# A change to a kernel

A Trainium2 kernel in raw Bass. Each change is traced through the code before it is run; then its result is given, and at the end why.

## The inputs

The reference program's inputs, by name, type and shape:

~~~text
x: float32 [3125, 128]
src: int32 [53125]
dst: int32 [53125]
edge_type_8: int32 [53125]
L0_gnn_W1: float32 [8, 128, 128]
L0_gnn_root1: float32 [128, 128]
L0_gnn_b1: float32 [128]
L0_gnn_W2: float32 [8, 128, 128]
L0_gnn_root2: float32 [128, 128]
L0_gnn_b2: float32 [128]
L0_gnn_W3: float32 [8, 128, 128]
L0_gnn_root3: float32 [128, 128]
L0_gnn_b3: float32 [128]
L1_gnn_W1: float32 [128, 128]
L1_gnn_b1: float32 [128]
L1_gnn_W2: float32 [128, 128]
L1_gnn_b2: float32 [128]
L1_gnn_gamma: float32 [128]
L1_gnn_beta: float32 [128]
~~~

## The kernel

This version passes the check below. Parts that the changes do not touch are left out, as marked.

~~~python
from contextlib import ExitStack
import concourse.bass as bass
from concourse import mybir
ALU = mybir.AluOpType
ACT = mybir.ActivationFunctionType
F32 = mybir.dt.float32
BF16 = mybir.dt.bfloat16
I32 = mybir.dt.int32
I16 = mybir.dt.int16
U8 = mybir.dt.uint8
AXIS_X = mybir.AxisListType.X
ds = bass.ds
P = 128
REL = 8
PARTS = 3
LAYERS = 4
GIN = LAYERS - 1
LAST_REL = GIN - 1
# ... lines 19 to 23 left out
SPAN = 64
# ... lines 25 to 31 left out
CHUNK = 16
# ... lines 33 to 35 left out
EARLY_SUMS = (4, 4, 4, 4, 4, 3, 1, 1)
LATE_SUMS = (4, 4, 4, 4, 3, 2, 1, 1, 1, 1)
SUM_BLOCKS = (EARLY_SUMS, EARLY_SUMS, LATE_SUMS, LATE_SUMS)
BANKS = 2
H_BANKS = 3
A_BANKS = 3
REACH = 12
HOTS = 6
# ... lines 44 to 50 stand in the diff
FILLS = 4
REGS = 16
FORE = 48
FORE_RING = 12
FORE_PACE = 2
FORE_SPAN = 48
FORE_LEAD = 18
KEY_BANK = 64
# ... lines 59 to 64 left out
def plan(nodes, edges):
    tiles, blocks = cdiv(edges, P), cdiv(nodes, P)
    per_block = cdiv(edges, nodes)
    assert (blocks - 1) * per_block < tiles <= blocks * per_block
    assert tiles % CHUNK == 0 and edges == per_block * nodes
    assert all(sum(groups) == blocks for groups in SUM_BLOCKS)
    return tiles, blocks, per_block
def gnn_kernel(nc, x, src_t, dst_t, type_t, limits, w_rel, root_w, bias_w,
               gin_w1, gin_b1, gin_w2, gin_b2, gamma, beta, out, tables, recip_rows, EDGES):
    N, D = x.shape
    TILES, BLOCKS, DEG = plan(N, EDGES)
    LAST = BLOCKS - 1
    FULL = LAST * P
# ... lines 78 to 84 left out
    assert REL * (PAD_NODE + 1) < 2 ** 15
# ... lines 86 to 89 left out
    assert all(P * t // DEG - FORE_LEAD >= s for t, s in enumerate(fore_start))
# ... lines 91 to 93 left out
    SUMS = [len(groups) for groups in SUM_BLOCKS]
    SUMS_TO = [sum(SUMS[:L]) for L in range(LAYERS + 1)]
    span_of = [[(sum(groups[:k]), sum(groups[:k + 1])) for k in range(len(groups))] for groups in SUM_BLOCKS]
    sums_with = [[k for k in range(len(groups)) for _ in range(groups[k])] for groups in SUM_BLOCKS]
    def pieces(L, t):
        s, found = start_of[t], []
        for k, (b0, b1) in enumerate(span_of[L]):
            lo, hi = max(s, P * b0), min(s + SPAN, P * b1)
            if lo < hi:
                found.append((k, lo - P * b0, lo - s, hi - lo))
        return found
    tiles_of = [[[t for t in range(TILES) if any(p[0] == k for p in pieces(L, t))] for k in range(SUMS[L])]
                for L in range(LAYERS)]
    first = [[tiles[0] for tiles in layer] for layer in tiles_of]
    last = [[tiles[-1] for tiles in layer] for layer in tiles_of]
    assert all(pieces(L, last[L][k])[0][0] == k and len(pieces(L, last[L][k])) == 2
               for L in range(LAYERS) for k in range(SUMS[L] - 1))
    assert TILES % BATCH == 0 and TILES % REGS == 0 and all(last[L][SUMS[L] - 1] == TILES - 1 for L in range(LAYERS))
    def turn_of(L, b, half):
        k = sums_with[L][b]
        pace = 3 if k < SUMS[L] - LATE_GROUPS else 1
        return last[L][k] + 3 + pace * (2 * (b - span_of[L][k][0]) + half)
# ... lines 116 to 120 left out
    CHUNKS_OUT = [(WIDE * q, min(WIDE * (q + 1), N)) for q in range(cdiv(N, WIDE))]
    FULL_OUT = H_BANKS + A_BANKS
    TAIL_OUT = N - WIDE * FULL_OUT
    assert len(CHUNKS_OUT) == FULL_OUT + 1 and NA % 4 == 0
    dense_at, after = {}, 0
    for b in range(BLOCKS):
        for part in range(PARTS):
            after = max(after, last[LAST_REL][sums_with[LAST_REL][b]]
                        + DENSE_AFTER[SUM_BLOCKS[LAST_REL][sums_with[LAST_REL][b]] - 1])
            dense_at[b, part] = after
            after += DENSE_STEP
    assert FORE % BATCH == 0
    def key_pieces(t):
        s, found = fore_start[t], []
        for j in range(KEY_BANKS):
            lo, hi = max(s, KEY_BANK * j), min(s + FORE_SPAN, KEY_BANK * (j + 1))
            if lo < hi:
                found.append((j, REL * (lo - KEY_BANK * j), REL * (lo - s), REL * (hi - lo)))
        return found
    KEY_BANKS = cdiv(fore_start[FORE - 1] + FORE_SPAN, KEY_BANK)
    key_tiles = [[t for t in range(FORE) if any(p[0] == j for p in key_pieces(t))] for j in range(KEY_BANKS)]
    assert KEY_BANK * KEY_BANKS <= P * SUM_BLOCKS[0][0] and FORE < first[0][1]
# ... lines 143 to 146 left out
    for j in range(0, KEY_BANKS, 2):
        at = head_order.index(("fore", key_tiles[min(j + 1, KEY_BANKS - 1)][-1])) + 3
        head_order.insert(min(at, len(head_order)), ("banks", j))
    assert HEAD < last[0][0] and HEAD - FORE < SELS
    key_rows = nc.dram_tensor("key_rows", (1, HALO + COLS * P), I16, kind="Internal").ap()
    h_tables = [nc.dram_tensor(f"h_table{l}", (NP * REL, D), F32, kind="Internal").ap() for l in range(GIN)]
# ... lines 153 to 155 left out
    assert LATE_TILES < BATCH and 2 * LATE_BLOCKS >= 2 and P * LATE_TILES < DEG * KEY_BANK
    x0_table = nc.dram_tensor("x0_table", (NP, D), F32, kind="Internal").ap()
    xr_table = nc.dram_tensor("xr_table", (NP, D), F32, kind="Internal").ap()
    with ExitStack() as ctx:
        def sb(name, shape, dt=F32):
            return ctx.enter_context(nc.sbuf_tensor(name, shape, dt))
        def sem(name):
            return ctx.enter_context(nc.semaphore(name))
        x_rows = sb("x_rows", [P, BLOCKS, D])
        xT = sb("xT", [P, NP])
        rows = sb("rows", [P, SLOTS, D])
        sel = sb("sel", [P, SELS, SPAN])
        sel_all = sel[:].rearrange("p a k -> p (a k)")
        w_all = sb("w_all", [P, GIN, REL + 1, D])
        w_gin = sb("w_gin", [P, 2, D])
        vecs = sb("vecs", [P, 8])
        stage = sb("stage", [P, STAGES, REL * D])
# ... lines 173 to 179 left out
        ident = wide[:, 0:P]
# ... lines 181 to 190 left out
        bn = sb("bn", [P, max(SUMS), 6])
        agg_s = sb("agg_s", [P, 2, 4 * P])
        hid = sb("hid", [P, 2, 4 * P])
        key_sums = hid
# ... lines 195 to 211 left out
        xr_rows = shared(BLOCKS * D).rearrange("p (b f) -> p b f", f=D)
        iota_i = shared(EARLY + NP).bitcast(I32)
        all_sums = shared(NP)
        fore_rows = shared(FORE * D).rearrange("p (a f) -> p a f", f=D)
# ... lines 216 to 218 left out
        assert taken[-1] <= OWN + BLOCKS * NA // 4
# ... lines 220 to 222 left out
        assert taken[7] - taken[6] == EARLY + NP and taken[8] - taken[6] >= FORE_RING * KEYS
        y_rows = xr_rows
        scratch = sb("scratch", [P, BLOCKS * PARTS * D // 2])
# ... lines 226 to 230 left out
        xp = scratch[:].bitcast(BF16).rearrange("p (b a f) -> p b a f", a=PARTS, f=D)
# ... lines 232 to 237 left out
        more_stage = scratch[:, CHUNK_KEYS + 2 * HALO:CHUNK_KEYS + 2 * HALO + MORE_STAGES * REL * D].rearrange("p (a k) -> p a k", a=MORE_STAGES)
        assert CHUNK_KEYS + 2 * HALO + MORE_STAGES * REL * D <= BLOCKS * PARTS * D // 2
# ... lines 240 to 242 left out
        assert room + 2 * LATE_KEYS <= BLOCKS * PARTS * D // 2 and HOTS * (HOT + P) // 2 + 2 * HOT <= CHUNK_KEYS + 2 * HALO
        key_turn = agg_s[:, 0, 0:2 * P].bitcast(I16).rearrange("p (q k) -> p q k", k=P)
        match = agg_s[:].rearrange("p a k -> p (a k)").bitcast(BF16).rearrange("p (a k) -> p a k", a=BATCH)
        xr_ring = agg_s[:].rearrange("p a (b f) -> p (a b) f", f=D)
# ... lines 247 to 250 left out
        assert 2 * SPARE <= 2 * D * ((GIN - 1) * (REL + 1) + REL)
# ... lines 252 to 263 left out
        ps_agg = [bank(f"ps_agg{n}") for n in range(BANKS)]
        ps_h = [bank(f"ps_h{n}") for n in range(H_BANKS)]
        ps_a = [bank(f"ps_a{n}") for n in range(A_BANKS)]
        ps_out = ps_h + ps_a + [ps_agg[(SUMS_TO[GIN] - 2) % BANKS]]
# ... lines 268 to 286 left out
        s_diff = sem("s_diff")
        s_code = sem("s_code")
        s_clear = sem("s_clear")
        s_base_i = sem("s_base_i")
        s_apart = sem("s_apart")
        s_hot = sem("s_hot")
# ... lines 293 to 298 stand in the diff
        s_p2 = sem("s_p2")
        s_fill = sem("s_fill")
        s_dense = sem("s_dense")
        s_tail = sem("s_tail")
        s_out = sem("s_out")
        s_agg = sem("s_agg")
# ... lines 305 to 337 left out
        s_hturn = sem("s_hturn")
# ... lines 339 to 342 left out
        s_x1 = sem("s_x1")
        s_xr = sem("s_xr")
        s_keep = sem("s_keep")
        s_xr_out = sem("s_xr_out")
        s_w1 = sem("s_w1")
        s_hid = sem("s_hid")
        s_w2 = sem("s_w2")
# ... lines 350 to 367 left out
        def nodes_of(b):
            return P if b < LAST else ND_LAST
        def wait_sums(eng, L, k, fast):
            if fast and k == SUMS[L] - 1:
                eng.wait_ge(s_mm, (TILES * (L + 1) - FORE) // BATCH)
            elif fast:
# ... lines 374 to 383 stand in the diff
                eng.wait_ge(s_close, earlier + 1)
        def sums_of(L, k):
            return ps_agg[(SUMS_TO[L] + k) % BANKS][:, 0:P * SUM_BLOCKS[L][k]]
        def nodes_in(L, k):
            return slice(P * span_of[L][k][0], P * span_of[L][k][1])
        def half_bank(L, b, half):
# ... lines 390 to 394 left out
        def turn_x(pe, g):
# ... lines 396 to 399 left out
            for b in range(b0, b1):
                mm = nc.tensor.transpose(ps_agg[g % 2][:, P * (b - b0):P * (b - b0) + P], xn0[:, b, :], ident[:])
            mm.then_inc(s_xturn, 1)
        def transform(pe, L, b, half):
            if half == 0:
# ... lines 405 to 407 left out
                elif b == span_of[L - 1][sums_with[L - 1][b]][0]:
                    if b == 0 and L == 1:
                        pe.wait_ge(s_wr, 16 * (GIN - 1))
                    pe.wait_ge(s_close, SUMS_TO[L - 1] + sums_with[L - 1][b] + 1)
            earlier = 2 * table_of(L, b) + half - H_BANKS
            if earlier >= 0:
                pe.wait_ge((s_evA, s_evD)[earlier % 2], earlier // 2 + 1)
# ... lines 415 to 422 stand in the diff
            else:
                b0, b1 = span_of[L][k]
                pe.wait_ge(s_xr, k + 1)
                nc.tensor.matmul(psum, xr_rows[:, b0, :], wide[:, 0:P * (b1 - b0)], start=True, stop=False)
                for b in range(b0 + 1, b1):
                    nc.tensor.matmul(psum[:, P * (b - b0):P * (b - b0) + P], xr_rows[:, b, :], ident[:],
                                     start=False, stop=False)
        def sum_tile(pe, L, t):
            G = TILES * L + t
            if G % BATCH == 0:
                pe.wait_ge(s_sel, (G - FORE) // BATCH + 1)
# ... lines 434 to 440 stand in the diff
                if t == last[L][k] and k < SUMS[L] - 1:
                    mm.then_inc(s_sums, 1)
            if t % BATCH == BATCH - 1:
                mm.then_inc(s_mm, 1)
        def fore_tile(pe, t):
            for j, at, in_window, width in key_pieces(t):
# ... lines 447 to 452 left out
            for j, at, in_window, width in key_pieces(t):
                mm = nc.tensor.matmul(ps_a[j % A_BANKS][:, at:at + width], fore_rows[:, t, :],
                                      fore_sel[:, t % FORE_RING, in_window:in_window + width], start=False,
                                      stop=(t == key_tiles[j][-1]))
            mm.then_inc(s_fore, 1)
        def key_banks(pe, j):
# ... lines 459 to 461 left out
            for r in range(REL):
                mm = nc.tensor.matmul(sums_of(0, 0)[:, KEY_BANK * j:KEY_BANK * (j + banks)], w_all[:, 0, r, :],
                                      by_relation[:, :, r], start=False, stop=False)
            mm.then_inc(s_key_used, 1)
        def late_pairs(pe, t):
            pe.wait_ge(s_late_made, t + 2)
            for n in range(LATE_BLOCKS):
                mm = nc.tensor.matmul(ps_a[n][:], late_from[:, t % 2, P * n:P * n + P], late_to[:, t % 2, :],
                                      start=(t == 0), stop=(t == LATE_TILES - 1))
            mm.then_inc(s_late_used, 1)
        def late_sums(pe, L):
# ... lines 473 to 475 left out
            for n, b in enumerate(late_blocks):
                count, slot = nodes_of(b), slot_of[table_of(L, b)]
                by_relation = late_edges[0:count, n, :].rearrange("p (n r) -> p n r", r=REL)
                for r in range(REL):
                    mm = nc.tensor.matmul(sums_of(L, 0)[:, 0:KEY_BANK], stage[0:count, slot, D * r:D * r + D],
                                          by_relation[:, :, r], start=False, stop=False)
            mm.then_inc(s_late_sums, 1)
        def turn_back(pe, k):
            pe.wait_ge(s_close, SUMS_TO[LAST_REL] + k + 1)
# ... lines 485 to 490 stand in the diff
            if a >= A_BANKS:
                pe.wait_ge(s_add, a - A_BANKS + 1)
            nc.tensor.matmul(ps_a[a % A_BANKS][:, 0:HOT], low[:, a % HOTS, :], hot[:, a % HOTS, :],
                             start=True, stop=True).then_inc(s_step, 1)
        def fill_of(b):
            return fills[b % FILLS]
        def wait_dense(pe, b, part):
            k = sums_with[LAST_REL][b]
            if part == 0:
                pe.wait_ge(s_fill, b + 1)
            pe.wait_ge((s_p0, s_p1, s_p2)[part], k + 1)
        def dense(pe, b, part):
            wait_dense(pe, b, part)
            if b == 0 and part == 0:
                pe.wait_ge(s_evA, BLOCKS * GIN)
                pe.wait_ge(s_evD, BLOCKS * GIN)
                pe.wait_ge(s_add, TILES)
            for q in range(FULL_OUT):
                mm = nc.tensor.matmul(ps_out[q][:], xp[:, b, part, :], fill_of(b)[:, WIDE * q:WIDE * q + WIDE],
                                      start=(b == 0 and part == 0), stop=False)
            if part == PARTS - 1:
                mm.then_inc(s_dense, 1)
        def dense_tail(pe, b):
            if b == 0:
                pe.wait_ge(s_x1, SUMS[LAST_REL] - 1)
                pe.wait_ge(s_tail, 1)
            pe.wait_ge(s_p2, sums_with[LAST_REL][b] + 1)
            for part in range(PARTS):
                mm = nc.tensor.matmul(ps_out[FULL_OUT][:, 0:TAIL_OUT], xp[:, b, part, :], fill_tail[:, b, :],
                                      start=(b == 0 and part == 0), stop=(b == LAST and part == PARTS - 1))
            if b == LAST:
                mm.then_inc(s_out, 1)
        def dense_last(pe, q):
            for part in range(PARTS):
                if q == 0:
                    wait_dense(pe, LAST, part)
# ... lines 527 to 540 stand in the diff
            pe.wait_ge(s_close, SUMS_TO[GIN] + k + 1)
            if k >= 1:
                pe.wait_ge(s_hid, k)
            W = P * SUM_BLOCKS[GIN][k]
            nc.tensor.matmul(ps_h[0][:, 0:W], w_gin[:, 0, :], agg_s[:, k % 2, 0:W],
                             start=True, stop=True).then_inc(s_w1, 1)
        def gin_second(pe, k):
            pe.wait_ge(s_hid, k + 1)
            if k >= 1:
                pe.wait_ge(s_z, k)
            W = P * SUM_BLOCKS[GIN][k]
            nc.tensor.matmul(ps_h[1][:, 0:W], w_gin[:, 1, :], hid[:, k % 2, 0:W],
                             start=True, stop=True).then_inc(s_w2, 1)
        def scalar_sd(act, g):
            b0, b1 = x_groups[g]
            act.wait_ge(s_mv, g + 1)
            nc.scalar.activation(ln_sd[:, b0:b1], ln_mv[:, b0:b1, 1], ACT.Sqrt, bias=vecs[:, 7:8]).then_inc(s_sd, 1)
        def scalar_xT(act, g):
            b0, b1 = x_groups[g]
            act.wait_ge(s_xturn, g + 1)
            nc.scalar.copy(xT[:, P * b0:P * b1], ps_agg[g % 2][:, 0:P * (b1 - b0)]).then_inc(s_xT, 1)
# ... lines 562 to 568 left out
        def key_whole(act, j):
# ... lines 570 to 572 left out
            nc.scalar.copy(key_sums[:, j % 2, :], ps_a[j % A_BANKS][:]).then_inc(s_key_bank, 1)
# ... lines 574 to 576 left out
        def evacuate(eng, copy, L, b, half):
            H = table_of(L, b)
            eng.wait_ge(s_h, 2 * H + half + 1)
            if stores_of(slot_of[H], H):
                eng.wait_ge(s_stage[slot_of[H]], 32 * stores_of(slot_of[H], H))
            copy(stage_of(H)[:, 512 * half:512 * half + 512], half_bank(L, b, half)[:]
                 ).then_inc((s_evA, s_evD)[half], 1)
        def close_rel(act, L, k, fast):
            wait_sums(act, L, k, fast)
            nc.scalar.activation(xT[:, nodes_in(L, k)], sums_of(L, k), ACT.Relu,
                                 bias=vecs[:, L:L + 1]).then_inc(s_close, 1)
# ... lines 588 to 594 stand in the diff
            b0, b1 = span_of[LAST_REL][k]
            act.wait_ge(s_mv, GROUPS + k + 1)
            nc.scalar.activation(ln_sd[:, b0:b1], ln_mv[:, b0:b1, 1], ACT.Sqrt, bias=vecs[:, 7:8]).then_inc(s_sd, 1)
        def close_ln(act, k, fast):
            b0, b1 = span_of[LAST_REL][k]
            act.wait_ge(s_nm, k + 1)
            if fast and b1 > XR_RING:
                act.wait_ge(s_keep, sums_with[LAST_REL][b1 - 1 - XR_RING] + 1)
            for b in range(b0, b1):
                mine = xr_ring[:, b % XR_RING, :] if fast else xr_rows[:, b, :]
                done = nc.scalar.activation(mine, x_rows[:, b, :], ACT.Relu, bias=ln_nm[:, b:b + 1],
                                            scale=ln_rs[:, b:b + 1])
            done.then_inc(s_xr, 1)
        def ring_of(k):
            b0, b1 = span_of[LAST_REL][k]
            return xr_ring[:, b0 % XR_RING:b0 % XR_RING + b1 - b0, :]
        def rest_of(k):
            b0, b1 = span_of[LAST_REL][k]
            return rest[:, 0:D * (b1 - b0)].rearrange("p (b f) -> p b f", f=D)
        def part_of(k, part):
# ... lines 615 to 622 stand in the diff
        def fill(act, b):
            if b == 0:
                act.wait_ge(s_add, TILES)
                act.wait_ge(s_late_sums, GIN - 1)
                for n in range(STAGES):
                    act.wait_ge(s_stage[n], 32 * stores_of(n, BLOCKS * GIN))
            if b >= FILLS:
                act.wait_ge(s_dense, b - FILLS + 1)
            nc.scalar.copy(fill_of(b), adjacency[:, b, 0:SPARE]).then_inc(s_fill, 1)
        def fill_rest(act):
            nc.scalar.copy(fill_tail, adjacency[:, :, SPARE:N]).then_inc(s_tail, 1)
        def close_agg(act, k, fast):
            wait_sums(act, GIN, k, fast)
            if k >= 2:
                act.wait_ge(s_w1, k - 1)
            nc.scalar.copy(agg_s[:, k % 2, 0:P * SUM_BLOCKS[GIN][k]], sums_of(GIN, k)).then_inc(s_close, 1)
        def close_gin(act, k):
            W = P * SUM_BLOCKS[GIN][k]
            act.wait_ge(s_w1, k + 1)
            nc.scalar.activation(hid[:, k % 2, 0:W], ps_h[0][:, 0:W], ACT.Relu, bias=vecs[:, 3:4]).then_inc(s_hid, 1)
            act.wait_ge(s_w2, k + 1)
            nc.scalar.activation(xT[:, nodes_in(GIN, k)], ps_h[1][:, 0:W], ACT.Identity,
                                 bias=vecs[:, 4:5]).then_inc(s_z, 1)
# ... lines 646 to 653 left out
            nc.scalar.activation(hot[:, a % HOTS, :], apart[:, a % 2, :], ACT.Relu, bias=ones[:, 0:1], scale=-1.0
                                 ).then_inc(s_hot, 1)
        def away(act, a):
            if a >= 2:
                act.wait_ge(s_hot, a - 1)
            nc.scalar.activation(apart[:, a % 2, :], iota[:, EARLY:EARLY + HOT], ACT.Abs, bias=code[:, a:a + 1]
# ... lines 660 to 666 stand in the diff
                                 ).then_inc(s_hid, 1)
        def out_z(act, q):
            lo, hi = CHUNKS_OUT[q]
            act.wait_ge(s_w2, q + 1)
            nc.scalar.activation(xT[:, lo:hi], ps_out[q][:, 0:hi - lo], ACT.Identity, bias=vecs[:, 4:5]
                                 ).then_inc(s_z, 1)
        def scalar_layer(act, L, fast, behind_first=None):
            for k in range(SUMS[L]):
                if k == 1 and behind_first:
                    behind_first()
                if L < LAST_REL:
                    close_rel(act, L, k, fast)
                    for b in range(*span_of[L][k]):
                        evacuate(act, nc.scalar.copy, L + 1, b, 0)
                elif L == LAST_REL:
                    close_hid(act, k, fast)
                    close_sd(act, k)
                    close_ln(act, k, fast)
                else:
                    close_agg(act, k, fast)
# ... lines 687 to 727 left out
        def match_tile(dve, t):
            c, at = t // CHUNK, P * (t % CHUNK)
            if t % CHUNK == 0:
                dve.wait_ge(s_chunk[c % 2], 16 * (c // 2 + 1))
            done = nc.vector.tensor_scalar(match[:, t % BATCH, :], chunks[:, c % 2, at:at + 2 * P], key_f[:, t:t + 1],
                                           0.0, ALU.is_equal, ALU.add, accum_out=count[:, t // BATCH % 2, t % BATCH:t % BATCH + 1])
# ... lines 734 to 754 left out
        def close_residual(dve, k):
            b0, b1 = span_of[LAST_REL][k]
            dve.wait_ge(s_hturn, k + 1)
            nc.vector.tensor_tensor(x_rows[:, b0:b1, :].rearrange("p b f -> p (b f)"),
                                    sums_of(LAST_REL, k),
                                    x_rows[:, b0:b1, :].rearrange("p b f -> p (b f)"), ALU.add).then_inc(s_x1, 1)
            dve.wait_ge(s_x1, k + 1)
# ... lines 762 to 768 left out
        def close_rstd(dve, k):
            b0, b1 = span_of[LAST_REL][k]
# ... lines 771 to 775 left out
        def close_keep(dve, k, fast):
            b0, b1 = span_of[LAST_REL][k]
            dve.wait_ge(s_xr, k + 1)
            nc.vector.tensor_tensor(x_rows[:, b0:b1, :], x_rows[:, b0:b1, :], ring_of(k) if fast else xr_rows[:, b0:b1, :],
                                    ALU.add).then_inc(s_keep, 1)
        def split_rest(dve, k):
# ... lines 782 to 788 stand in the diff
        def close_stats(dve, k):
            b0, b1 = span_of[GIN][k]
            dve.wait_ge(s_z, k + 1)
            nc.vector.bn_stats(bn[:, k, :], xT[:, P * b0:P * (b1 - 1) + nodes_of(b1 - 1)]).then_inc(s_bn, 1)
        def code_block(dve):
            nc.vector.tensor_scalar(hi_i, src_i, 7, None, ALU.arith_shift_right).then_inc(s_code, 1)
        def code_low(dve):
            dve.wait_ge(s_code, 1)
            nc.vector.scalar_tensor_tensor(lo_f, hi_i[:, 0:TILES], -float(P), src_i[:, 0:TILES], ALU.mult, ALU.add
                                           ).then_inc(s_code, 1)
        def code_whole(dve):
            nc.vector.scalar_tensor_tensor(code, hi_i[:, 0:TILES], -float(REACH), code, ALU.mult, ALU.subtract
                                           ).then_inc(s_code, 1)
        def code_pads(dve):
# ... lines 803 to 806 left out
            nc.vector.tensor_tensor(code[:, TILES - 1:TILES], code[:, TILES - 1:TILES], small[:, 0:1], ALU.add
# ... lines 808 to 817 left out
        def add(dve, a, node):
            if a == 0:
                dve.wait_ge(s_clear, CLEARS)
            else:
                dve.wait_ge(s_add, a)
            dve.wait_ge(s_step, a + 1)
# ... lines 824 to 835 stand in the diff
            nc.vector.bn_stats(bn[:, q, :], xT[:, lo:hi]).then_inc(s_bn, 1)
        def store_rows(sp, L, b):
            H = table_of(L, b)
            rows_out = h_tables[L][REL * P * b:REL * P * (b + 1), :].rearrange("(p r) o -> p r o", r=REL)
            rows_in = stage_of(H).rearrange("p (r o) -> p r o", o=D)
            sp.wait_ge(s_evA, H + 1)
# ... lines 842 to 844 left out
        def store_xr(sp, k):
            b0, b1 = span_of[LAST_REL][k]
            sp.wait_ge(s_xr, k + 1)
# ... lines 848 to 852 left out
        def wait_table(pool, L):
            if L == GIN:
                pool.wait_ge(s_xr_out, 16 * SUMS[LAST_REL])
# ... lines 856 to 860 left out
        assert turn_of(0, 0, 1) >= CHUNK * (2 + len(CHUNK_BEHIND) - 3)
# ... lines 862 to 865 left out
        def _(sp):
# ... lines 867 to 891 left out
            small_loads += [(vecs[:, L:L + 1], bias_w[L].rearrange("(p o) -> p o", o=1)) for L in range(GIN)]
            small_loads += [(w_gin[:, 0, :], gin_w1), (w_gin[:, 1, :], gin_w2)]
            small_loads += [(vecs[:, 3 + n:4 + n], v.rearrange("(p o) -> p o", o=1))
# ... lines 895 to 903 left out
            assert 2 * SP_BRANCH >= len(small_loads)
            sp.wait_ge(s_flag, 1)
            fast = sp.value_load(flag[0:1, 0:1], min_val=0, max_val=1)
# ... lines 907 to 909 left out
            with sp.If(fast != 0):
# ... lines 911 to 928 left out
            with sp.Else():
# ... lines 930 to 938 left out
                for k in range(SUMS[LAST_REL]):
# ... lines 940 to 948 left out
        def _(pool):
# ... lines 950 to 967 left out
            fast = pool.value_load(flag[0:1, 0:1], min_val=0, max_val=1)
# ... lines 969 to 972 left out
            with pool.If(fast != 0):
# ... lines 974 to 1001 left out
        def _(act):
            def finish():
                act.wait_ge(s_fin, 1)
                nc.scalar.activation(small[:, 3:4], small[:, 2:3], ACT.Sqrt, bias=vecs[:, 7:8]).then_inc(s_fin_sd, 1)
# ... lines 1006 to 1024 left out
            nc.scalar.copy(key_turn[:, 0:whole, :], ps_keys[:, 0:whole * P].rearrange("p (q k) -> p q k", k=P)
                           ).then_inc(s_key_copy, 1)
            nc.scalar.copy(key_turn[0:COLS - whole * P, whole, :],
                           ps_keys[0:COLS - whole * P, whole * P:whole * P + P]).then_inc(s_key_copy, 1)
            scalar_xT(act, 0)
            for g in range(GROUPS):
                if g + 1 < GROUPS:
                    scalar_xT(act, g + 1)
                for b in range(*x_groups[g]):
                    evacuate(act, nc.scalar.copy, 0, b, 0)
                    evacuate(act, nc.scalar.copy, 0, b, 1)
                if g == 2:
                    act.wait_ge(s_pool_const, 5)
                    nc.scalar.copy(iota[:], iota_i).then_inc(s_iota, 1)
            act.wait_ge(s_w, 16 * (GIN + GIN + 2 + 4))
            act.wait_ge(s_flag, 1)
            fast = act.value_load(flag[0:1, 0:1], min_val=0, max_val=1)
            with act.If(fast != 0):
                for j in range(KEY_BANKS):
                    key_whole(act, j)
                def clear_adjacency():
# ... lines 1046 to 1050 left out
                    for b in range(BLOCKS):
                        nc.scalar.copy(clear[:, NA // 4 * b:NA // 4 * (b + 1)],
# ... lines 1053 to 1055 left out
                    own = bass.AP(own.tensor, own.offset, [own.ap[0], [NA + P, LAST], [1, P]])
                    nc.scalar.copy(own, ident.unsqueeze(1).to_broadcast([P, LAST, P])).then_inc(s_clear, 1)
                    nc.scalar.copy(adjacency[:, LAST, FULL:N], ident[:, 0:ND_LAST]).then_inc(s_clear, 1)
                def after_first():
                    clear_adjacency()
                    act.wait_ge(s_late_used, LATE_TILES)
                    for n in range(LATE_BLOCKS):
                        nc.scalar.copy(late_edges[:, n, :], ps_a[n][:]).then_inc(s_late_edges, 1)
                scalar_layer(act, 0, True, after_first)
                act.wait_ge(s_match, TILES // BATCH)
                for t in range(turn_of(1, LAST, 1) + 2):
                    if t < TILES:
                        hots(act, t)
                    for k in range(SUMS[1]):
                        if last[1][k] + 1 == t:
                            close_rel(act, 1, k, True)
                    for b in range(BLOCKS):
                        if turn_of(1, b, 0) + 1 == t:
                            evacuate(act, nc.scalar.copy, 2, b, 0)
# ... lines 1075 to 1082 stand in the diff
                for when, n, work, given in sorted(todo, key=lambda item: item[:2]):
# ... lines 1084 to 1090 stand in the diff
                finish()
            with act.Else():
                act.wait_ge(s_x0, 16 * GROUPS)
                for L in range(LAYERS):
                    index = idx if L < GIN else src_i
                    with act.Fori(0, TILES) as t:
                        act.wait_ge(g_mm, BLOCKS * TILES * L + BLOCKS * t + 1)
                        nc.scalar.copy(col_i[:], index[:, ds(t, 1)]).then_inc(g_idx, 1)
# ... lines 1099 to 1101 left out
        def _(dve):
            def finish():
# ... lines 1104 to 1106 left out
                nc.vector.tensor_tensor(small[:, 5:6], small[:, 4:5], vecs[:, 5:6], ALU.mult).then_inc(s_fin, 1)
# ... lines 1108 to 1110 left out
                nc.vector.tensor_tensor(small[:, 6:7], vecs[:, 6:7], small[:, 7:8], ALU.subtract).then_inc(s_fin, 1)
                dve.wait_ge(s_keep, SUMS[LAST_REL])
                for q in range(GROUPS):
                    b0, b1 = x_groups[q]
                    dve.wait_ge(s_yturn, q + 1)
                    nc.vector.tensor_tensor(y_rows[:, b0:b1, :].rearrange("p b f -> p (b f)"),
                                            ps_agg[q % BANKS][:, 0:D * (b1 - b0)],
                                            x_rows[:, b0:b1, :].rearrange("p b f -> p (b f)"), ALU.add).then_inc(s_yout, 1)
            nc.vector.memset(x_rows[:, LAST, :], 0.0).then_inc(s_const, 1)
            nc.vector.memset(wide[:], 0.0).then_inc(s_const, 1)
            nc.vector.memset(vecs[:, 7:8], LN_EPS).then_inc(s_const, 1)
# ... lines 1122 to 1133 left out
            nc.vector.tensor_tensor(dst_f, dst_i, dst_pad, ALU.add).then_inc(s_edge_f, 1)
            dve.wait_ge(s_src, 32)
            dve.wait_ge(s_edge_f, 2)
            nc.vector.scalar_tensor_tensor(key_f[:], dst_f, float(REL), type_i[:], ALU.mult, ALU.add
# ... lines 1138 to 1144 left out
            nc.vector.scalar_tensor_tensor(dev, dst, float(DEG), tile_at[:, 0:TILES], ALU.mult, ALU.subtract
                                           ).then_inc(s_broke, 1)
            dve.wait_ge(s_base, 1)
            nc.vector.tensor_tensor(code, dst, ps_base[:, 0:TILES], ALU.subtract).then_inc(s_diff, 1)
# ... lines 1149 to 1167 left out
            nc.vector.scalar_tensor_tensor(idx[:], src_i[:], float(REL), type_i[:], ALU.mult, ALU.add
                                           ).then_inc(s_idx, 1)
            dve.wait_ge(s_pool_const, 4)
            nc.vector.tensor_tensor(key_near, key_f[:, 0:FORE], fore_at, ALU.subtract).then_inc(s_near, 1)
# ... lines 1172 to 1174 left out
            fast = dve.value_load(flag[0:1, 0:1], min_val=0, max_val=1)
            with dve.If(fast != 0):
# ... lines 1177 to 1199 left out
                for s in range(done_to, turn_of(0, LAST, 1) + AHEAD + 1):
# ... lines 1201 to 1218 left out
                for s in range(TILES + AHEAD):
# ... lines 1220 to 1223 left out
                    if s >= ADD_BEHIND:
                        if (s - ADD_BEHIND) % REGS == 0:
                            nodes = first_nodes(dve, s - ADD_BEHIND)
                        add(dve, s - ADD_BEHIND, nodes.pop(0))
# ... lines 1228 to 1230 left out
                for b in range(BLOCKS):
                    if turn_of(1, b, 1) + AHEAD + 2 >= TILES + AHEAD:
                        evacuate(dve, nc.vector.tensor_copy, 2, b, 1)
                for a in range(TILES - A_BEHIND, TILES):
                    add(dve, a, nodes.pop(0))
                L, todo = LAST_REL, []
# ... lines 1237 to 1244 stand in the diff
                    while todo and todo[0][0] <= s:
                        when, n, work, given = todo.pop(0)
                        work(dve, *given)
                for when, n, work, given in todo:
# ... lines 1249 to 1256 stand in the diff
                nc.vector.bn_aggr(small[:, 1:3], bn[:, 0:outs, :].rearrange("p b s -> p (b s)")).then_inc(s_fin, 1)
                finish()
            with dve.Else():
                dve.wait_ge(s_iota, 1)
                nc.vector.memset(norm[:], 0.0).then_inc(g_found, 1)
                for c in range(CHUNKS):
                    dve.wait_ge(s_chunk[c % 2], 16 * (c // 2 + 1))
                    with dve.Fori(0, TILES) as t:
# ... lines 1265 to 1271 left out
                        nc.vector.tensor_tensor(norm[:, ds(t, 1)], norm[:, ds(t, 1)], small[:, 4:5], ALU.add
# ... lines 1273 to 1279 left out
                for L in range(LAYERS):
                    if L:
                        dve.wait_ge(g_agg, SUMS_TO[L])
                    nc.vector.memset(all_sums, 0.0).then_inc(g_zero, 1)
                    dve.wait_ge(g_zero, L + 1)
                    with dve.Fori(0, TILES) as t:
                        for b in range(BLOCKS):
# ... lines 1287 to 1296 left out
                            nc.vector.tensor_tensor(all_sums[:, block_of(b)], all_sums[:, block_of(b)],
                                                    ps_a[0][:, 0:P], ALU.add).then_inc(g_add, 1)
                    for k in range(SUMS[L]):
                        if L < LAST_REL:
                            for b in range(*span_of[L][k]):
                                evacuate(dve, nc.vector.tensor_copy, L + 1, b, 1)
                        elif L == LAST_REL:
                            close_residual(dve, k)
                            close_rstd(dve, k)
                            close_keep(dve, k, False)
                        else:
                            close_stats(dve, k)
                dve.wait_ge(s_bn, SUMS[GIN])
                nc.vector.bn_aggr(small[:, 1:3], bn[:, 0:SUMS[GIN], :].rearrange("p b s -> p (b s)")).then_inc(s_fin, 1)
                finish()
        @block.tensor
        def _(pe):
            def finish():
                for q in range(GROUPS):
                    b0, b1 = x_groups[q]
                    pe.wait_ge(s_y, q + 1)
                    if q >= BANKS:
                        pe.wait_ge(s_yout, q - BANKS + 1)
                    for b in range(b0, b1):
                        at = P * (b - b0)
                        mm = nc.tensor.transpose(ps_agg[q % BANKS][:, at:at + P], y_turn[:, q % 2, at:at + P], ident[:])
                    mm.then_inc(s_yturn, 1)
# ... lines 1324 to 1326 left out
            for q in range(cdiv(COLS, P)):
                n = min(P, COLS - P * q)
                mm = nc.tensor.transpose(ps_keys[0:n, P * q:P * q + P], key_f[:, P * q:P * q + n], ident[:])
            mm.then_inc(s_key_turn, 1)
# ... lines 1331 to 1351 left out
                    pe.wait_ge(s_metric, 1)
                    pe.wait_ge(s_const, 5)
                    nc.tensor.matmul(ps_total[:, 0:1], ones[:], small[:, 0:1], start=True, stop=True
                                     ).then_inc(s_total, 1)
            pe.wait_ge(s_w, 16 * (GIN + GIN + 2 + 4))
            pe.wait_ge(s_key_copy, 2)
# ... lines 1358 to 1364 stand in the diff
                    elif what == "tile":
                        sum_tile(pe, 0, n)
                    else:
                        key_banks(pe, n)
                for L in range(LAST_REL):
                    for t in range(0 if L else HEAD, TILES):
# ... lines 1371 to 1384 left out
                                transform(pe, L + 1, b, half)
                for a in range(TILES - A_BEHIND, TILES):
                    pairs(pe, a)
                L = LAST_REL
                for t in range(TILES):
                    sum_tile(pe, L, t)
# ... lines 1391 to 1411 stand in the diff
                    if q < FULL_OUT:
# ... lines 1413 to 1420 stand in the diff
            with pe.Else():
                pe.sem_inc(g_mm, 1)
                for L in range(LAYERS):
                    with pe.Fori(0, TILES) as t:
                        pe.wait_ge(g_row, 16 * TILES * L + 16 * t + 16)
                        for b in range(BLOCKS):
                            step = BLOCKS * TILES * L + BLOCKS * t + b
                            pe.wait_ge(g_sel, step + 1)
                            pe.wait_ge(g_add, step + 1)
                            nc.tensor.matmul(ps_a[0][:, 0:P], rows[:, 0, :], sel_all[:, 0:P], start=True, stop=True
# ... lines 1431 to 1437 stand in the diff
                            for b in range(*span_of[L][k]):
                                transform(pe, L + 1, b, 0)
                                transform(pe, L + 1, b, 1)
                        elif L == LAST_REL:
                            turn_back(pe, k)
                        else:
# ... lines 1444 to 1446 left out
def kernel(x, src, dst, edge_type_8, L0_gnn_W1, L0_gnn_root1, L0_gnn_b1, L0_gnn_W2, L0_gnn_root2, L0_gnn_b2,
# ... lines 1448 to 1452 left out
    N, D = x.shape
# ... lines 1454 to 1477 left out
    out = nc.dram_tensor("out", (N, D), F32, kind="ExternalOutput").ap()
    tables = [nc.dram_tensor(f"table{l}", (N, PARTS * D), BF16, kind="Internal").ap() for l in range(LAYERS)]
# ... lines 1480 to 1485 left out
~~~

## The check

Each version is built for the chip and then run in the instruction-level simulator with its race detector on. The run must end, and the outputs must be finite and agree with the reference within bounds. A version can fail by a data race, a semaphore race, a deadlock, NaN or inf, wrong values, a read of memory that it has not written, or a refusal by the build. The simulator fills memory that was never written with NaN and refuses most reads of bytes that still belong to an earlier tile. The race detector takes semaphore waits and drains, with what follows from them, as order. Queue order serves between TensorE's matmuls and transposes, except in the row-tile case below; on another engine it does not order a compute instruction's write after an earlier compute instruction's read, whatever the distance. It also counts as data races, when nothing orders them, two engines on one PSUM bank and 32-partition quadrant, reads included; two matmuls from different row tiles of one tiling mode into one bank and quadrant; and two Pool instructions in which different Q7 cores both read or both write the same 16 partitions, the cores being counted from each operand's start partition. A wait on an engine's compute instruction covers its earlier compute instructions. Most reads of SBUF or PSUM bytes last written under another tensor's name are refused, padding included.

## Change 1, to the kernel above

~~~diff
--- before.py
+++ after.py
@@ -44,7 +44,7 @@
 A_BEHIND = 4
 ADD_BEHIND = 20
 LO_BEHIND = 16
-DENSE_AFTER = (12, 12, 24, 24)
+DENSE_AFTER = (13, 13, 26, 26)
 DENSE_STEP = 3
 WIDE = 512
 XR_RING = 8
@@ -293,6 +293,9 @@
         s_low = sem("s_low")
         s_step = sem("s_step")
         s_add = sem("s_add")
+        s_uturn = sem("s_uturn")
+        s_ucopy = sem("s_ucopy")
+        s_u = sem("s_u")
         s_p0 = sem("s_p0")
         s_r1 = sem("s_r1")
         s_p1 = sem("s_p1")
@@ -374,10 +377,17 @@
                 eng.wait_ge(s_sums, SUMS_TO[L] - L + k + 1)
             else:
                 eng.wait_ge(g_agg, SUMS_TO[L] + k + 1)
-        def wait_bank(eng, L, k):
+        def products_at(k):
+            return P if SUM_BLOCKS[LAST_REL][k] <= 2 else 0
+        def products_of(k):
+            at = products_at(k)
+            return ps_agg[(SUMS_TO[LAST_REL] + k) % BANKS][:, at:at + P * SUM_BLOCKS[LAST_REL][k]]
+        def wait_bank(eng, L, k, fast):
             earlier = SUMS_TO[L] + k - BANKS
             if earlier < 0:
                 eng.wait_ge(s_xT, GROUPS)
+            elif fast and L == LAST_REL and k >= BANKS and products_at(k - BANKS) == 0:
+                eng.wait_ge(s_r1, k - BANKS + 1)
             elif SUMS_TO[LAST_REL] <= earlier < SUMS_TO[GIN]:
                 eng.wait_ge(s_x1, earlier - SUMS_TO[LAST_REL] + 1)
             else:
@@ -415,8 +425,8 @@
             nc.tensor.matmul(half_bank(L, b, half)[:], xT[:, block_of(b)],
                              w_all[:, L, 4 * half:4 * half + 4, :].rearrange("p r o -> p (r o)"),
                              start=True, stop=True).then_inc(s_h, 1)
-        def open_sums(pe, L, k):
-            wait_bank(pe, L, k)
+        def open_sums(pe, L, k, fast):
+            wait_bank(pe, L, k, fast)
             psum = sums_of(L, k)
             if L < GIN:
                 nc.tensor.matmul(psum, w_all[:, L, REL, :], xT[:, nodes_in(L, k)], start=True, stop=False)
@@ -434,7 +444,7 @@
             pe.wait_ge(s_row[G % SLOTS], 16 * ((G - FORE) // SLOTS + 1))
             for k, at, in_window, width in pieces(L, t):
                 if t == first[L][k]:
-                    open_sums(pe, L, k)
+                    open_sums(pe, L, k, True)
                 mm = nc.tensor.matmul(sums_of(L, k)[:, at:at + width], rows[:, G % SLOTS, :],
                                       sel[:, G % SELS, in_window:in_window + width], start=False,
                                       stop=(t == last[L][k]))
@@ -485,6 +495,19 @@
             for n in range(SUM_BLOCKS[LAST_REL][k]):
                 mm = nc.tensor.transpose(sums_of(LAST_REL, k)[:, P * n:P * n + P], hid[:, k % 2, P * n:P * n + P], ident[:])
             mm.then_inc(s_hturn, 1)
+        def turn_rows(pe, k):
+            pe.wait_ge(s_xr, k + 1)
+            if k >= BANKS:
+                pe.wait_ge(s_r1, k - BANKS + 1)
+            for n in range(SUM_BLOCKS[LAST_REL][k]):
+                mm = nc.tensor.transpose(products_of(k)[:, P * n:P * n + P], ring_of(k)[:, n, :], ident[:])
+            mm.then_inc(s_uturn, 1)
+        def products(pe, k):
+            pe.wait_ge(s_ucopy, k + 1)
+            for n in range(SUM_BLOCKS[LAST_REL][k]):
+                mm = nc.tensor.matmul(products_of(k)[:, P * n:P * n + P], hid[:, k % 2, P * n:P * n + P], w_gin[:, 0, :],
+                                      start=True, stop=True)
+            mm.then_inc(s_u, 1)
         def pairs(pe, a):
             pe.wait_ge(s_low, a + 1)
             pe.wait_ge(s_hot, a + 1)
@@ -527,14 +550,9 @@
                 mm = nc.tensor.matmul(ps_out[q][:], xp[:, LAST, part, :], fill_of(LAST)[:, WIDE * q:WIDE * q + WIDE],
                                       start=False, stop=(part == PARTS - 1))
             mm.then_inc(s_out, 1)
-        def out_first(pe, q):
-            lo, hi = CHUNKS_OUT[q]
-            pe.wait_ge(s_agg, q + 1)
-            nc.tensor.matmul(ps_out[q][:, 0:hi - lo], w_gin[:, 0, :], agg_s[:, q % 2, 0:hi - lo],
-                             start=True, stop=True).then_inc(s_w1, 1)
         def out_second(pe, q):
             lo, hi = CHUNKS_OUT[q]
-            pe.wait_ge(s_hid, q + 1)
+            pe.wait_ge((s_agg, s_hid)[q % 2], q // 2 + 1)
             nc.tensor.matmul(ps_out[q][:, 0:hi - lo], w_gin[:, 1, :], hid[:, q % 2, 0:hi - lo],
                              start=True, stop=True).then_inc(s_w2, 1)
         def gin_first(pe, k):
@@ -588,7 +606,7 @@
         def close_hid(act, k, fast):
             wait_sums(act, LAST_REL, k, fast)
             if k >= 2:
-                act.wait_ge(s_hturn, k - 1)
+                act.wait_ge(s_u if fast else s_hturn, k - 1)
             nc.scalar.activation(hid[:, k % 2, 0:P * SUM_BLOCKS[LAST_REL][k]], sums_of(LAST_REL, k), ACT.Relu,
                                  bias=vecs[:, LAST_REL:LAST_REL + 1]).then_inc(s_close, 1)
         def close_sd(act, k):
@@ -615,8 +633,11 @@
             b0, b1 = span_of[LAST_REL][k]
             return xp[:, b0:b1, part, :]
         def part0(act, k):
-            act.wait_ge(s_xr, k + 1)
-            nc.scalar.copy(part_of(k, 0), ring_of(k)).then_inc(s_p0, 1)
+            act.wait_ge(s_u, k + 1)
+            nc.scalar.copy(part_of(k, 0), products_of(k).rearrange("p (b f) -> p b f", f=D)).then_inc(s_p0, 1)
+        def rows_turned(act, k):
+            act.wait_ge(s_uturn, k + 1)
+            nc.scalar.copy(hid[:, k % 2, 0:P * SUM_BLOCKS[LAST_REL][k]], products_of(k)).then_inc(s_ucopy, 1)
         def part1(act, k):
             act.wait_ge(s_r1, k + 1)
             nc.scalar.copy(part_of(k, 1), rest_of(k)).then_inc(s_p1, 1)
@@ -660,7 +681,7 @@
                                  ).then_inc(s_apart, 1)
         def out_hid(act, q):
             lo, hi = CHUNKS_OUT[q]
-            act.wait_ge(s_w1, q + 1)
+            act.wait_ge(s_out, q + 1)
             if q >= 2:
                 act.wait_ge(s_w2, q - 1)
             nc.scalar.activation(hid[:, q % 2, 0:hi - lo], ps_out[q][:, 0:hi - lo], ACT.Relu, bias=vecs[:, 3:4]
@@ -782,7 +803,8 @@
             dve.wait_ge(s_p0, k + 1)
             if k:
                 dve.wait_ge(s_p2, k)
-            nc.vector.tensor_tensor(rest_of(k), ring_of(k), part_of(k, 0), ALU.subtract).then_inc(s_r1, 1)
+            nc.vector.tensor_tensor(rest_of(k), products_of(k).rearrange("p (b f) -> p b f", f=D), part_of(k, 0), ALU.subtract
+                                    ).then_inc(s_r1, 1)
         def part2(dve, k):
             dve.wait_ge(s_p1, k + 1)
             nc.vector.tensor_tensor(part_of(k, 2), rest_of(k), part_of(k, 1), ALU.subtract).then_inc(s_p2, 1)
@@ -824,12 +846,13 @@
             mine = adjacency[:, :, ds(node, REACH)]
             nc.vector.tensor_tensor(mine, ps_a[a % A_BANKS][:, 0:HOT].rearrange("p (b d) -> p b d", d=REACH), mine,
                                     ALU.add).then_inc(s_add, 1)
-        def out_copy(dve, q):
+        def out_relu(dve, q):
             lo, hi = CHUNKS_OUT[q]
             dve.wait_ge(s_out, q + 1)
             if q >= 2:
-                dve.wait_ge(s_w1, q - 1)
-            nc.vector.tensor_copy(agg_s[:, q % 2, 0:hi - lo], ps_out[q][:, 0:hi - lo]).then_inc(s_agg, 1)
+                dve.wait_ge(s_w2, q - 1)
+            nc.vector.tensor_scalar(hid[:, q % 2, 0:hi - lo], ps_out[q][:, 0:hi - lo], vecs[:, 3:4], 0.0, ALU.add, ALU.max
+                                    ).then_inc(s_agg, 1)
         def out_stats(dve, q):
             lo, hi = CHUNKS_OUT[q]
             dve.wait_ge(s_z, q + 1)
@@ -1075,8 +1098,11 @@
                 L, todo = LAST_REL, []
                 for k in range(SUMS[L]):
                     t = last[L][k]
-                    todo += [(t, k, close_hid, (k, True)), (t + 5, k, close_sd, (k,)), (t + 8, k, close_ln, (k, True)),
-                             (t + 8.2, k, part0, (k,)), (t + 12, k, part1, (k,))]
+                    few = products_at(k) > 0
+                    todo += [(t, k, close_hid, (k, True)), (t + (4 if few else 5), k, close_sd, (k,)),
+                             (t + (6 if few else 8), k, close_ln, (k, True)),
+                             (t + (7.5 if few else 11.2), k, rows_turned, (k,)),
+                             (t + (9.5 if few else 14.2), k, part0, (k,)), (t + (11 if few else 17), k, part1, (k,))]
                 for b in range(BLOCKS):
                     todo.append((0 if b < FILLS else dense_at[b - FILLS, PARTS - 1] + 1, b, fill, (b,)))
                 todo.append((1, 0, fill_rest, ()))
@@ -1084,7 +1110,7 @@
                     work(act, *given)
                 outs = len(CHUNKS_OUT)
                 for q in range(outs + 1):
-                    if q < outs:
+                    if q < outs and q % 2 == 1:
                         out_hid(act, q)
                     if q >= 1:
                         out_z(act, q - 1)
@@ -1237,8 +1263,10 @@
                 AHEAD = SELS - BATCH
                 for k in range(SUMS[L]):
                     t = last[L][k] + AHEAD
-                    todo += [(t + 4, k, close_residual, (k,)), (t + 8, k, close_rstd, (k,)), (t + 12, k, split_rest, (k,)),
-                             (t + 12.5, k, close_keep, (k, True)), (t + 14, k, part2, (k,))]
+                    few = products_at(k) > 0
+                    todo += [(t + (3 if few else 4), k, close_residual, (k,)), (t + (5.5 if few else 8), k, close_rstd, (k,)),
+                             (t + (8.5 if few else 12.5), k, close_keep, (k, True)),
+                             (t + (10.5 if few else 16), k, split_rest, (k,)), (t + (12 if few else 19), k, part2, (k,))]
                 todo.sort(key=lambda item: item[:2])
                 for s in range(TILES):
                     select(dve, L, s)
@@ -1249,8 +1277,8 @@
                     work(dve, *given)
                 outs = len(CHUNKS_OUT)
                 for q in range(outs + 2):
-                    if q < outs:
-                        out_copy(dve, q)
+                    if q < outs and q % 2 == 0:
+                        out_relu(dve, q)
                     if q >= 2:
                         out_stats(dve, q - 2)
                 dve.wait_ge(s_bn, outs)
@@ -1358,7 +1386,7 @@
             pe.wait_ge(s_flag, 1)
             fast = pe.value_load(flag[0:1, 0:1], min_val=0, max_val=1)
             with pe.If(fast != 0):
-                open_sums(pe, 0, 0)
+                open_sums(pe, 0, 0, True)
                 for what, n in head_order:
                     if what == "fore":
                         fore_tile(pe, n)
@@ -1391,21 +1419,36 @@
                     if t == LATE_SUM:
                         late_sums(pe, L)
                     for k in range(SUMS[L]):
+                        few = products_at(k) > 0
                         if last[L][k] + 3 == t:
                             turn_back(pe, k)
+                        if last[L][k] + (7 if few else 11) == t:
+                            turn_rows(pe, k)
+                        if last[L][k] + (9 if few else 14) == t:
+                            products(pe, k)
                     for b in range(LAST):
                         for part in range(PARTS):
                             if dense_at[b, part] == t:
                                 dense(pe, b, part)
-                for k in range(SUMS[L]):
-                    if last[L][k] + 3 >= TILES:
-                        turn_back(pe, k)
+                ended = SUMS[L] - 2
+                assert span_of[L][ended] == (LAST - 1, LAST) and span_of[L][ended + 1] == (LAST, BLOCKS)
+                assert last[L][ended - 1] + 9 < TILES <= last[L][ended] + 9 and last[L][ended] + 3 < TILES
+                turn_back(pe, ended + 1)
+                if last[L][ended] + 7 >= TILES:
+                    turn_rows(pe, ended)
+                for b in range(LAST - 2):
+                    dense_tail(pe, b)
+                products(pe, ended)
                 for b in range(LAST - 1):
-                    dense_tail(pe, b)
-                for b in range(LAST):
                     for part in range(PARTS):
                         if dense_at[b, part] >= TILES:
                             dense(pe, b, part)
+                dense_tail(pe, LAST - 2)
+                dense(pe, LAST - 1, 0)
+                turn_rows(pe, ended + 1)
+                dense(pe, LAST - 1, 1)
+                products(pe, ended + 1)
+                dense(pe, LAST - 1, 2)
                 dense_tail(pe, LAST - 1)
                 outs = len(CHUNKS_OUT)
                 for q in range(outs + 2):
@@ -1413,8 +1456,6 @@
                         dense_last(pe, q)
                     elif q == FULL_OUT:
                         dense_tail(pe, LAST)
-                    if 1 <= q <= outs:
-                        out_first(pe, q - 1)
                     if q >= 2:
                         out_second(pe, q - 2)
                 finish()
@@ -1431,7 +1472,7 @@
                                              ).then_inc(g_mm, 1)
                     pe.wait_ge(g_add, BLOCKS * TILES * (L + 1) + 1)
                     for k in range(SUMS[L]):
-                        open_sums(pe, L, k)
+                        open_sums(pe, L, k, False)
                         nc.tensor.matmul(sums_of(L, k), ident[:], all_sums[:, nodes_in(L, k)], start=False,
                                          stop=True).then_inc(g_agg, 1)
                         if L < LAST_REL:
~~~

### Trace

1. The diff, hunk by hunk.
- `DENSE_AFTER` grows by one or two tiles: only `dense_at` moves.
- New semaphores `s_uturn`, `s_ucopy`, `s_u`.
- `products_at` / `products_of` give a region of sum k's own `ps_agg` bank. `wait_bank` gets `fast` and may wait on `s_r1`.
- `open_sums` takes `fast`; its call sites in `sum_tile`, the fast start and the slow branch are altered.
- PE gains `turn_rows` and `products`, which use `ring_of`, `hid`, `w_gin[:, 0]` and `ps_agg`.
- `out_first` goes; `out_second` waits on `s_agg` or `s_hid` by parity.
- `close_hid` waits on `s_u`; `part0` reads `products_of`; `rows_turned` is new; `out_hid` waits on `s_out`.
- `split_rest` reads PSUM; `out_copy` becomes `out_relu`.
- The ACT, DVE and PE schedules are re-timed, and the end of PE interleaves `dense_tail` with the last products.

2. Numbers. `LATE_SUMS` has 10 groups, 25 blocks. `SUMS_TO` = 0, 8, 16, 26, 36. In layer 2, sum k is in bank (16+k) % 2 = k % 2. Groups 0 to 4 (4, 4, 4, 4, 3 blocks) have `products_at` 0; groups 5 to 9 (2, 1, 1, 1, 1) have 128. So products_of(5) is columns 128 to 384 of bank 1, products_of(6) columns 128 to 256 of bank 0, and products_of(8) columns 128 to 256 of bank 0. All fit in 512 columns.

3. Early groups: does the `s_r1` wait deadlock? open_sums(2) waits for `s_r1` ≥ 1, that is split_rest(0), which needs `s_p0`, hence `s_u`, hence products(0) at last+14 on PE. Sum 2 opens a four-block group later, less one 64-node window, far beyond 14 tiles for any in-degree that satisfies `FORE < first[0][1]` (48 tiles short of four blocks). Sum 6 waits on split_rest(4); group 5's two blocks lie between, and products(4) again comes first. This wait also puts the reads of products(0 to 4) before the next opening of their bank. It closes.

4. `hid` reuse. rows_turned(k) overwrites `hid[:, k % 2]` after `s_uturn`; turn_back(k) read it earlier, and `s_uturn` sits on a later PE instruction, so that read is covered. close_hid(k+2) waits `s_u` ≥ k+1, after products(k) read it. It closes.

5. Ring reads by PE. `turn_rows` waits `s_xr` ≥ k+1. ACT's rows_turned(k) waits `s_uturn` before a later close_ln can reuse those slots in ACT's list. It closes.

6. Late groups: what orders the reads of products(5) against sum 7 in bank 1? For open_sums(7), earlier = 16+7−2 = 21. The new branch needs `products_at(k - BANKS) == 0`, but `products_at(5)` is 128. The next branch applies: `eng.wait_ge(s_x1, earlier - SUMS_TO[LAST_REL] + 1)`, that is `s_x1` ≥ 6. This covers nothing after close_residual(5).
The later readers of bank 1 are rows_turned(5) on ACT (`products_of(k)`), part0(5) on ACT, and split_rest(5) on DVE, which signals `s_r1`. Sum 7 writes columns 0 to 128 of that bank on all partitions.

7. Does some other PE wait cover it? Window starts must advance from just below the end of group 5 to 64 nodes past it before sum 7 opens. A tile spans 128/DEG nodes, so that is about DEG/2 tiles after last[2][5]; for DEG around 15, about 8. products(5) is issued at last+9, and part0(5) is listed at 9.5.
If sum 7 opens by tile last+9, its later matmuls run beside part0(5). If it opens after, open_sums(7) still waits only for `s_x1` ≥ 6. PE's other waits near there: turn_rows(6) asks `s_r1` ≥ 5, which is split_rest(4); dense for blocks of group 5 starts at last+13 or later; turn_rows(7), the first to ask `s_r1` ≥ 6, comes after sum 7 has closed. `s_sel` and `s_row` concern selection and row loads; DVE's selections run well ahead of these works, by `AHEAD`, so they are not shown to follow split_rest(5).
Disjoint columns do not help: the Trainium skill's PSUM page says that two engines on one bank and quadrant collide whatever the columns, reads included. A PE write of sum 7 and the ACT read in part0(5) are unordered.

8. Written bits at the same place. `products` uses `start=True`. By the PSUM page this clears the bits of the whole 2 KiB bank on the written quadrants. If sum 7 is already open at last+9, its next matmul overwrites instead of adding. The exact `start_of` is left out, so that consequence depends on a tile or so.

9. The end of PE needs no estimate. `ps_out[FULL_OUT]` is ps_agg[(26−2) % 2] = bank 0, and products_of(8) is bank 0 as well. The order is turn_rows(8), then dense_tail(0) to dense_tail(21), then products(8), then dense_tail(22).
dense_tail(0) waits `s_x1` ≥ 9, `s_tail` and `s_p2`, none of which needs rows_turned(8). So PE writes bank 0 while ACT copies it in rows_turned(8): unordered.
If turn_rows(8) is issued inside the tile loop, the same holds; dense_tail(0) still has no `s_ucopy` wait.

10. Values there: dense_tail(0) opens with `start=True` on columns 0 to `TAIL_OUT`, an accumulation left open. products(8) then clears bank 0's bits with its own `start=True`, and dense_tail(22) with `start=False` overwrites, losing blocks 0 to 21. On a chip that is certain, a wrong result for the last output chunk, and it stands beside the race.

11. Remaining places. `out_relu`: one PSUM tensor input, `vecs` as pointer scalar, SBUF output, legal for VectorE. out_relu(q) waits `s_w2` ≥ q−1, after the reader of that `hid` slot. `out_second` counts: q = 0, 2, 4, 6 give `s_agg` 1 to 4; q = 1, 3, 5 give `s_hid` 1 to 3. In the fast branch nothing else printed raises these. `split_rest` has one PSUM input and one SBUF input, legal.
Algebra: relu of (A·(u W1) + b1) equals the old order, so dropping `out_first` is sound.

12. Weighing. Two faults share one cause: products placed in a bank that PE goes on using for another accumulation. The unordered accesses come first, in the layer-2 sums 7 to 9 and again in dense_tail against rows_turned(8); no printed wait joins them, so the race detector should stop the run on a PSUM bank conflict. On a chip the cleared bits would give wrong values. The forecast is a data race.

Verdict before the run: it fails with a data race (chance of passing: 6 in 100).

### Result

The version failed with a data race.

~~~text
PsumBankConflict: PSUM bank conflict (core 0): Activation READ(ps_agg1) and the earlier PE WRITE(ps_agg1) both use PSUM bank 1, partitions 0-31, and nothing orders them: the earlier instruction is PE instruction #2494 and engine Activation is only synchronized with PE instructions through #2481.
Prior Instruction I-20876 :  PE Matmult out=[dt.float32@ps_agg1_set:[[512, 128], [1, 19]]] in=[dt.float32@sel_set+1325:[[2048, 128], [1, 19]], dt.float32@rows_set+2560:[[4096, 128], [1, 128]]] start_tensor_calc=False stop_tensor_calc=False tile_size=(128, 128) tile_position=(0, 0) 
Current Instruction I-7503 : ACT TensorCopy wait:S[s_u]>=6 out=[dt.bfloat16@scratch_set+7296:[[9600, 128], [384, 2], [1, 128]]] in=[dt.float32@ps_agg1_set+128:[[512, 128], [1, 256]]]  update:S[s_p0]++1
~~~

## Trying a fix

Steps 6 and 7 found it: part0(5), wait s_u>=6, reads ps_agg1_set+128 beside sum 7's PE write #2494, ordered only through #2481. Sum openings need s_r1. Steps 9 and 10 name the same slip in dense_tail, which also has to follow products(8).

~~~diff
--- before.py
+++ after.py
@@ -387,5 +387,5 @@
             if earlier < 0:
                 eng.wait_ge(s_xT, GROUPS)
-            elif fast and L == LAST_REL and k >= BANKS and products_at(k - BANKS) == 0:
+            elif fast and L == LAST_REL and k >= BANKS:
                 eng.wait_ge(s_r1, k - BANKS + 1)
             elif SUMS_TO[LAST_REL] <= earlier < SUMS_TO[GIN]:
@@ -536,5 +536,5 @@
         def dense_tail(pe, b):
             if b == 0:
-                pe.wait_ge(s_x1, SUMS[LAST_REL] - 1)
+                pe.wait_ge(s_r1, SUMS[LAST_REL] - 1)
                 pe.wait_ge(s_tail, 1)
             pe.wait_ge(s_p2, sums_with[LAST_REL][b] + 1)
@@ -1437,6 +1437,4 @@
                 if last[L][ended] + 7 >= TILES:
                     turn_rows(pe, ended)
-                for b in range(LAST - 2):
-                    dense_tail(pe, b)
                 products(pe, ended)
                 for b in range(LAST - 1):
@@ -1444,5 +1442,6 @@
                         if dense_at[b, part] >= TILES:
                             dense(pe, b, part)
-                dense_tail(pe, LAST - 2)
+                for b in range(LAST - 1):
+                    dense_tail(pe, b)
                 dense(pe, LAST - 1, 0)
                 turn_rows(pe, ended + 1)
~~~

s_r1 follows s_p0, so it covers rows_turned, part0 and split_rest before a bank is reopened, and products clears written bits only between accumulations. The new risk is deadlock: sum 7 must open after products(5). The message's window, start 2771 in slot 20, fits 17 tiles per block, which likely opens sum 7 at last+10, one tile after products(5) at last+9. DVE's selections for split_rest then likely need only tiles already summed. Chance of passing: 86 in 100.

The patched version passed the check.

The pass confirms that the waits and the new order close without deadlock; it was not run on a chip. The patch cures the fault. It gives up the overlap of reading one group's products with the next sum in that bank, and moves `dense_tail(0)` to `dense_tail(21)` behind `products(8)`. No run tested the `dense_tail` edits alone. That products precede the reopening rested on left-out `start_of`. The column offset in `products_at` now protects nothing.

## Why change 1 failed

Two engines must not access one PSUM bank and quadrant at the same time, reads included and whatever the columns, as the Trainium skill's PSUM page states. The message shows such a pair in bank 1, on disjoint columns. Before the change `part0` read `ring_of(k)` in SBUF, so `s_x1` from `close_residual` was enough to reopen a bank. The skill's page measured the collision on trn2 with wrong data, so a chip is exposed whenever the two accesses overlap in time.

The trace in hindsight. Step 6 decided it, and step 7 named the very pair, a sum 7 matmul against `part0(5)`.

Step 7's "DEG around 15" was a guess, and step 8 left open whether sum 7 was already open at `products(5)`. The pass settles that: with the patch, `open_sums(7)` waits for `split_rest(5)`, which needs `products(5)`, so PE must issue `products(5)` first or the run could not end. The patch leaves that PE order as it was, so the sum 7 loss of step 8 does not arise.

Steps 9 and 10 hold by the printed code: `dense_tail` shared bank 0 with group 8, and `products(8)` cleared its written bits. The first race stopped the failing run before showing them. The patched version puts `products(8)` first and makes `dense_tail(0)` wait for `s_r1` ≥ 9.

To carry over. When a change puts a new intermediate into a PSUM bank used in rotation, check that the next opening of that bank is ordered after the last new reader, for every group size; disjoint columns give no protection.
